# A change to a kernel

A Trainium2 kernel in raw Bass. Each change is traced through the code before it is run; then its result is given, and at the end why.

## The inputs

From the reference program:

~~~python
kernel_name = 'mk_prb_d1_jaxref_r4_513f70'
~~~

The reference program's inputs, by name, type and shape:

~~~text
L0_attn_x: float32 [1, 2048, 512]
L0_attn_slope_rate: float32 [16, 1, 1]
L0_attn_W_qkvu: float32 [2048, 512]
L0_attn_W_out: float32 [512, 512]
L0_ffn_w_router: float32 [512]
L0_ffn_wq: float32 [512, 2048]
L0_ffn_bq: float32 [2048]
L0_ffn_wk: float32 [512, 1024]
L0_ffn_bk: float32 [1024]
L0_ffn_wv: float32 [512, 1024]
L0_ffn_bv: float32 [1024]
L0_ffn_wo: float32 [2048, 512]
L0_ffn_w_gate: float32 [512, 2048]
L0_ffn_w_up: float32 [512, 2048]
L0_ffn_w_down: float32 [2048, 512]
L0_ffn_ln1_w: float32 [512]
L0_ffn_ln2_w: float32 [512]
~~~

## The kernel

This version passes the check below. Parts that the changes do not touch are left out, as marked.

~~~python
import concourse.bass as bass
from concourse import mybir
from contextlib import ExitStack
P = 128
N_TOK, DM = 2048, 512
NH, DH = 16, 32
NK = DM // P
GROUP = 256
G = N_TOK // GROUP
CH = GROUP // P
N_TILES = N_TOK // P
SEL = N_TOK // 8
NS = SEL // P
FH, FKV, FD = 16, 8, 128
NPROJ = 8
PER_SLOT = NPROJ // CH
XT_AHEAD = 4
LN_AHEAD = 5
NX = 3
NBASE = 6
def build(nc, x, WT, WoT, s_hid, s_row, s_head, w_router, wq, bq, wk, bk, wv, bv, wo, w_gate, w_up,
          w_down, ln1, ln2, rope, scores, out):
    f32, f32r, bf16, i32 = mybir.dt.float32, mybir.dt.float32r, mybir.dt.bfloat16, mybir.dt.int32
    ALU, ACT = mybir.AluOpType, mybir.ActivationFunctionType
    V, S, T, Q = nc.vector, nc.scalar, nc.tensor, nc.gpsimd
# ... lines 26 to 31 left out
    with ctx:
        def sb(name, shape, dt=f32, c=ctx):
            return c.enter_context(nc.sbuf_tensor(name, shape, dt))
# ... lines 35 to 39 left out
        XX = sb("XX", [P, 2 * NX, DM])
        small = sb("small", [P, 200])
        taken = [0]
        def col(n):
            taken[0] += n
            assert taken[0] <= 200
            return small[:, taken[0] - n:taken[0]]
# ... lines 47 to 50 left out
        score_all, n_ge, n_gt, n_eq, rank, chosen, place, before = (col(N_TILES) for _ in range(8))
        stats = sb("stats", [P, NX, 6])
        mv = sb("mv", [P, NX, 2])
# ... lines 54 to 64 left out
        KT, QT, UT = (sb(n, [P, 2, NK, GROUP], f32, ca) for n in ("KT", "QT", "UT"))
        VT = sb("VT", [P, 2, CH, DM], f32, ca)
        BASE = sb("BASE", [P, NBASE, DM], f32, ca)
# ... lines 68 to 72 left out
        DEC = sb("DEC", [P, NH, P], f32, ca)
        QD = sb("QD", [P, NK, P], f32, ca)
        KD = sb("KD", [P, DM], f32, ca)
        A = sb("A", [P, NH, P], f32, ca)
        state, state_dec, kv_new = (sb(n, [P, NK, P], f32, ca) for n in ("state", "state_dec", "kv_new"))
        BM = sb("BM", [P, P], f32, ca)
# ... lines 79 to 82 left out
        X, XN = XX[:, 0:NX, :], XX[:, NX:, :]
# ... lines 84 to 101 left out
        CS = sb("CS", [P, 2, SEL], f32, cb)
# ... lines 103 to 110 left out
        ao = sb("ao", [P, NS, DM], f32, cb)
# ... lines 112 to 114 left out
        SM, PR = (sb(n, [P, 2, 3 * P], f32, cb) for n in ("SM", "PR"))
        PN = sb("PN", [P, 2, 3 * P], f32, cb)
# ... lines 117 to 119 left out
        cb.close()
        hs, xsn, xs = XX[:, 0:NS, :], XX[:, NS:2 * NS, :], XX[:, 2 * NS:, :]
        top, ntop, psum_, pinv = (fsmall[:, 4 * n:4 * n + 4].rearrange("p (a b) -> p a b", a=2) for n in range(4))
        sel_score, gate, sumsq, sd_s, r_s = (fsmall[:, 16 + 2 * n:18 + 2 * n] for n in range(5))
        def wide(w):
            return lambda i: w.rearrange("(k p) n -> p k n", p=P)[:, :, i * DM:(i + 1) * DM]
        def tall(w):
            return lambda i: w.rearrange("(h p) n -> p h n", p=P)[:, 4 * i:4 * i + 4, :]
# ... lines 128 to 134 left out
        PT_AT, PV_AT, WO_AT = 2, 3, 4
        STEPS = FH + WO_AT
        units_of_step = {1: (10,), 2: (11,), 3: (12,), 5: (13,), 7: (14,), 9: (15,)}
        def kq_unit(h):
            return 9 + h // 2 if h >= 4 else 6
        def kq_count(u):
            return sum(units[n][0][0] != "V" for n in range(u + 1))
# ... lines 142 to 145 left out
        B = [ctx.enter_context(nc.psum_tensor(f"bank{i}", [P, 512], f32)) for i in range(8)]
        def score_bank(N, half, b):
            return B[2 + b] if half and N >= N_TILES - CH else B[b]
        def xt_bank(M):
            return B[6] if M == 1 else B[5]
        def tiles4(ap):
            return ap.rearrange("p (k m) -> p k m", k=4)
        def sems(names):
            return [ctx.enter_context(nc.semaphore(n)) for n in names.split()]
        class Chain:
            def __init__(self, eng, done):
                self.eng, self.done, self.n = eng, done, 0
            def link(self, ins):
                self.n += 1
                ins.then_inc(self.done, 1)
                self.eng.wait_ge(self.done, self.n)
        x_in = sems("x_in_0 x_in_1 x_in_2")
        const_in, sbc_in, score_out = sems("const_in sbc_in score_out")
        w_raw = sems("w_raw_k w_raw_q w_raw_v w_raw_u w_raw_o")
        stored = sems("stored_even stored_odd")
        raw_in = sems("raw_in_even raw_in_odd")
        part_in, picked, scattered = sems("part_in picked scattered")
        consts, slopes_ok, iota_ok, masks_ok, tok_ok, lag_ok = sems("consts slopes_ok iota_ok masks_ok tok_ok lag_ok")
        decays_ok, dec_ok, bm_ok, causal_ok = sems("decays_ok dec_ok bm_ok causal_ok")
        w_hi, w_lo, w_lo_pool = sems("w_hi w_lo w_lo_pool")
        var_ok, sd_ln_ok, xn_ok, score_ok, base_ok = sems("var_ok sd_ln_ok xn_ok score_ok base_ok")
        xt_ps, xt_hi, xt_lo, proj_ps, proj_sb = sems("xt_ps xt_hi xt_lo proj_ps proj_sb")
        k_hi, q_hi, k_lo, q_lo, q_dec, kt_ps, k_dec = sems("k_hi q_hi k_lo q_lo q_dec kt_ps k_dec")
        s_ps, masked, inter_ps, kv_ps, kv_masked, pv_ps = sems("s_ps masked inter_ps kv_ps kv_masked pv_ps")
        state_dk, state_ok, uo_ok, sq_ok, uo_hi, uo_lo = sems("state_dk state_ok uo_ok sq_ok uo_hi uo_lo")
        rms_ps, sd_o_ok, out_ps, final_ok = sems("rms_ps sd_o_ok out_ps final_ok")
        compared, tied, counted = sems("compared tied counted")
        rank_ok, cnt_ps, oh_ok, idx_ps, idx_ok = sems("rank_ok cnt_ps oh_ok idx_ps idx_ok")
        dve_chain, pool_chain = sems("dve_chain pool_chain")
        fw_hi, fw_lo = sems("fw_hi fw_lo")
        var_s_ok, sd_s_ok, hs_ok, ht_ps, tab_ps = sems("var_s_ok sd_s_ok hs_ok ht_ps tab_ps")
        cs_ok, ht_hi, ht_lo = sems("cs_ok ht_hi ht_lo")
        unit_ps, unit_b, staged_ok, unit_hi, unit_lo = sems("unit_ps unit_b staged_ok unit_hi unit_lo")
        sc_ps, sm_ok, exp_ok, pn_ok, pt_ps, pt_hi, pt_lo = sems("sc_ps sm_ok exp_ok pn_ok pt_ps pt_hi pt_lo")
        ot_ps, ot_hi, ot_lo, wo_ps, gate_ok = sems("ot_ps ot_hi ot_lo wo_ps gate_ok")
        g_ps, u_ps, sg_ok, mt_ok, mt_hi, mt_lo = sems("g_ps u_ps sg_ok mt_ok mt_hi mt_lo")
        down_ps, delta_ok = sems("down_ps delta_ok")
        def last_use(b):
            if b < 0:
                return unit_ps, 0
            k, i = order[b][0], int(order[b][1])
            if k in "KVQ":
                return unit_ps, [u for u, (name, _) in enumerate(units) if name == order[b]][-1] + 1
            return {"O": (wo_ps, 4 * i + 4), "G": (g_ps, 2 * i + 2), "U": (u_ps, 2 * i + 2),
                    "D": (down_ps, i + 1)}[k]
        def proj_tiles(N):
            group = N // CH + 1
            return [NPROJ * group + PER_SLOT * (N % CH) + i for i in range(PER_SLOT)] if group < G else []
        slots_of_chunks = range(-CH, N_TILES)
        block = ctx.enter_context(nc.Block())
        @block.sync
        def _(sp):
            def load_x(M):
                if M >= NX:
                    sp.wait_ge(base_ok, M - NX + 1)
                sp.dma_start(X[:, M % NX, :], x_t[M]).then_inc(x_in[M % NX], 16)
            def load_block(b):
                k = order[b]
                if b >= 2:
                    sp.wait_ge(fw_hi, b - 1), sp.wait_ge(fw_lo, b - 1)
                sp.dma_start(raw[b % 2][:], source[k[0]](int(k[1]))).then_inc(raw_in[b % 2], 16)
            def store(N):
                sp.wait_ge(final_ok, N + 1)
                sp.dma_start(out_t[N], BASE[:, N % NBASE, :]).then_inc(stored[N % 2], 16)
# ... lines 215 to 225 left out
            for N in slots_of_chunks:
                M = N + LN_AHEAD
# ... lines 228 to 240 left out
                if N == N_TILES - CH:
# ... lines 242 to 244 left out
                    sp.wait_ge(counted, N_TILES)
                    sp.dma_start(bqk[:, 0:FKV], bk).then_inc(part_in, 16)
                    sp.dma_start(bqk[:, FKV:], bq).then_inc(part_in, 16)
                    sp.dma_start(ln12[:, 0, :], ln1).then_inc(part_in, 16)
                    sp.dma_start(ln12[:, 1, :], ln2).then_inc(part_in, 16)
                    sp.dma_start(bvb[:], bv.partition_broadcast(P)).then_inc(part_in, 16)
                    load_block(2)
            store(N_TILES - 2)
# ... lines 253 to 259 left out
        def _(act):
            def weights_hi(n):
                act.wait_ge(w_raw[n], 16)
                q = (1, 0, 2, 3, 0)[n]
                dst, src = (Wh[:, :, q * DM:(q + 1) * DM], raw_qkvu[n]) if n < 4 else (Woh[:], raw_wo)
                S.activation(dst, src, ACT.Copy).then_inc(w_hi, 1)
            def ln_sd(first, count):
                act.wait_ge(var_ok, first + count), act.wait_ge(consts, 1)
                s = first % NX
                S.activation(sd_ln[:, s:s + count], mv[:, s:s + count, 1], ACT.Sqrt, bias=eps_ln)\
                    .then_inc(sd_ln_ok, count)
            def xt_high(M):
                act.wait_ge(xt_ps, M + 1)
                act.wait_ge(proj_ps, NPROJ * max(M // CH - 1, 0))
                bank = xt_bank(M)
                S.activation(xTh[:, M // CH % 2, :, M % CH * P:(M % CH + 1) * P], tiles4(bank[:]), ACT.Copy)\
                    .then_inc(xt_hi, 1)
            def evacuate(tile):
# ... lines 278 to 293 left out
                else:
                    dst = {"K": KT, "Q": QT, "U": UT}[name][:, g % 2, 2 * j:2 * j + 2, :].rearrange("p k m -> p (k m)")
                S.activation(dst, B[2 + tile % 2][:], ACT.Silu if name in "KQ" else ACT.Copy).then_inc(proj_sb, 1)
            def k_high(N):
                act.wait_ge(proj_sb, NPROJ * (N // CH) + 2)
                act.wait_ge(s_ps, 2 * N), act.wait_ge(k_lo, N)
                cols = slice(N % CH * P, (N % CH + 1) * P)
                S.activation(kh[:], KT[:, N // CH % 2, :, cols], ACT.Copy).then_inc(k_hi, 1)
            def q_high(N, half):
                act.wait_ge(proj_sb, NPROJ * (N // CH) + 4), act.wait_ge(bm_ok, 1)
                act.wait_ge(s_ps, 2 * N + half), act.wait_ge(q_lo, 2 * N + half)
                cols = slice(N % CH * P, (N % CH + 1) * P)
                for r in range(4):
                    rows = slice(DH * r, DH * r + DH)
                    ins = S.activation(QBh[rows, :, r, :], QT[rows, N // CH % 2, 2 * half:2 * half + 2, cols], ACT.Copy)
                ins.then_inc(q_hi, 1)
            def count_marks(tiles):
                for n in tiles:
                    act.wait_ge(compared, n + 1)
                    S.activation(above_me[n % 2], above_me[n % 2], ACT.Copy, accum_out=n_ge[:, n:n + 1])\
                        .then_inc(counted, 1)
            def rms_sd(N):
                act.wait_ge(rms_ps, N + 1)
                act.wait_ge(final_ok, N)
                S.activation(sd_o, B[7][:, 0:1], ACT.Sqrt, scale=1.0 / DM, bias=eps_rms).then_inc(sd_o_ok, 1)
            def decay_tables(part):
                act.wait_ge(iota_ok, 3), act.wait_ge(lag_ok, 1), act.wait_ge(slopes_ok, 1)
                for h in range(part * NH // 2, (part + 1) * NH // 2):
                    S.activation(DEC[:, h, :], lag, ACT.Exp, scale=nshead[:, h:h + 1])
                if part:
                    for k in range(NK):
                        S.activation(QD[:, k, :], ahead, ACT.Exp, scale=nshid[:, k:k + 1])
                    S.activation(bdec, shid, ACT.Exp, scale=-float(P))
                    S.activation(KD[:], KD[:], ACT.Exp, scale=age).then_inc(decays_ok, 1)
            def block_hi(b):
                act.wait_ge(raw_in[b % 2], 16 * (b // 2 + 1))
                act.wait_ge(*last_use(b - 3))
                S.activation(whi[b % 3][:], raw[b % 2][:], ACT.Copy).then_inc(fw_hi, 1)
            act.wait_ge(consts, 1)
            S.activation(sd_ln[:, NX - 1:NX], eps_ln, ACT.Sqrt)
# ... lines 334 to 339 left out
            for N in slots_of_chunks:
                tiles = proj_tiles(N)
                M = N + LN_AHEAD
# ... lines 343 to 369 left out
                    weights_hi(3)
                if N + XT_AHEAD < N_TILES and N != -1:
                    xt_high(N + XT_AHEAD)
                if tiles and N != -1:
                    evacuate(tiles[2])
                if N == -2:
                    weights_hi(4)
                count_marks(rank_in.get((N, 2), ()))
                if N >= N_TILES - CH:
                    block_hi(N - (N_TILES - CH))
                if N >= 0:
                    act.wait_ge(uo_ok, N + 1)
                    act.wait_ge(rms_ps, N)
                    S.activation(sq[:], tiles4(B[4][:]), ACT.Square).then_inc(sq_ok, 1)
                    act.wait_ge(out_ps, N), act.wait_ge(uo_lo, N)
                    S.activation(uoh[:], uo[:], ACT.Copy).then_inc(uo_hi, 1)
                if tiles:
                    evacuate(tiles[3])
            def norm_sd(n, func_input, scale, bias):
                S.activation(sd_s, func_input, ACT.Sqrt, scale=scale, bias=bias).then_inc(sd_s_ok, 1)
            def hidden_high(n):
                act.wait_ge(ht_ps, n + 1), act.wait_ge(part_in, 16 * 5)
                if n:
                    act.wait_ge(unit_ps, len(units))
                else:
                    act.wait_ge(kt_ps, N_TILES - 1), act.wait_ge(k_lo, N_TILES)
                    act.wait_ge(q_lo, 2 * N_TILES)
                for k in range(NK):
                    ins = S.activation(HTh[:, k, :], B[k // 2][:, (k % 2) * SEL:(k % 2 + 1) * SEL], ACT.Copy,
                                       scale=ln12[:, n, k:k + 1])
                    if k % 2:
                        ins.then_inc(ht_hi, 1)
            def unit_bias(u):
                k, p = units[u]
                if k[0] == "V":
                    return
                act.wait_ge(unit_ps, u + 1)
                if u >= 2:
                    act.wait_ge(staged_ok, u - 1)
                for i in range(2):
                    head = 4 * int(k[1]) + 2 * p + i + (FKV if k[0] == "Q" else 0)
                    ins = S.activation(qb[:, u % 2, i, :], B[u % 2][:, i * SEL:(i + 1) * SEL], ACT.Identity,
                                       bias=bqk[:, head:head + 1])
                ins.then_inc(unit_b, 1)
            def unit_dst(u, part):
                k, p = units[u]
                i = int(k[1])
                if k[0] == "V":
                    return (Vh, Vl)[part][:, p, i * DM:(i + 1) * DM]
                dst = ((KRh, KRl) if k[0] == "K" else (QRh, QRl))[part]
                return dst[:, 4 * i + 2 * p:4 * i + 2 * p + 2, :].rearrange("p h m -> p (h m)")
            def unit_high(u):
                act.wait_ge(staged_ok, u + 1)
                S.activation(unit_dst(u, 0), staged[:, u % 2, :], ACT.Copy).then_inc(unit_hi, 1)
            act.wait_ge(var_s_ok, 1)
            norm_sd(0, mv[:, 0:NS, 1], 1.0, eps_ln)
            rms_sd(N_TILES - 1)
            act.wait_ge(var_s_ok, 2)
            norm_sd(1, sumsq, 1.0 / DM, eps_rms)
            hidden_high(0)
            block_hi(2)
            for u in range(before_heads):
                unit_bias(u)
                if u:
                    unit_high(u - 1)
                if u % 2:
                    block_hi(u // 2 + 3)
            unit_high(before_heads - 1)
            S.activation(gate, sel_score, ACT.Exp, scale=-1.0).then_inc(gate_ok, 1)
            for h in range(STEPS):
                for u in units_of_step.get(h - 1, ()):
                    unit_high(u)
                if h < FH:
                    act.wait_ge(sm_ok, h + 1)
                    if h >= 2:
                        act.wait_ge(pn_ok, h - 1)
                    for t, cols in ((0, slice(0, P)), (1, slice(P, 3 * P))):
                        ins = S.activation(PR[:, h % 2, cols], SM[:, h % 2, cols], ACT.Exp, scale=float(FD) ** -0.5,
                                           bias=ntop[:, h % 2, t:t + 1], accum_out=psum_[:, h % 2, t:t + 1])
                    ins.then_inc(exp_ok, 1)
                p, g = h - PT_AT, h - PV_AT
                if 0 <= p < FH:
                    act.wait_ge(pt_ps, p + 1)
                    if p >= 2:
                        act.wait_ge(ot_ps, p - 1)
                    S.activation(PTh[:, p % 2, :], B[4][:, 0:3 * P], ACT.Copy).then_inc(pt_hi, 1)
                if 0 <= g < FH:
                    act.wait_ge(ot_ps, g + 1)
                    if g >= 2:
                        act.wait_ge(wo_ps, g - 1)
                    S.activation(OTh[:, g % 2, :], B[5][:, 0:SEL], ACT.Copy).then_inc(ot_hi, 1)
                for u in units_of_step.get(h, ()):
                    unit_bias(u)
                if h in split_after:
                    block_hi(block_of[split_after[h]])
            block_hi(14)
            act.wait_ge(var_s_ok, 3)
            norm_sd(2, sumsq, 1.0 / DM, eps_rms)
            hidden_high(1)
            for j in range(4):
                for p in range(2):
                    m = 2 * j + p
                    act.wait_ge(g_ps, m + 1)
                    if m >= 2:
                        act.wait_ge(mt_ok, m - 1)
                    S.activation(sg[:, m % 2, :], B[m % 2][:], ACT.Silu).then_inc(sg_ok, 1)
                block_hi(block_of[f"G{j}"] + 3) if block_of[f"G{j}"] + 3 < len(order) else None
                for p in range(2):
                    m = 2 * j + p
                    act.wait_ge(mt_ok, m + 1)
                    S.activation(QRh[:, 2 * m:2 * m + 2, :].rearrange("p h m -> p (h m)"), staged[:, m % 2, :],
                                 ACT.Copy).then_inc(mt_hi, 1)
                for b in range(block_of[f"G{j}"] + 4, (block_of[f"G{j + 1}"] if j < 3 else len(order)) + 3):
                    if b < len(order):
                        block_hi(b)
        @block.vector
        def _(dve):
            ch = Chain(dve, dve_chain)
            V.memset(eps_ln, 1e-5)
            V.memset(ones1, 1.0)
            V.memset(eps_rms, 1e-6).then_inc(consts, 1)
            def ln_stats(M):
                s = M % NX
                dve.wait_ge(x_in[s], 16 * (M // NX + 1))
                dve.wait_ge(xn_ok, max(M - NX + 1, 0))
                ch.link(V.bn_stats(stats[:, s, :], X[:, s, :]))
                V.bn_aggr(mv[:, s, :], stats[:, s, :]).then_inc(var_ok, 1)
            def ln_norm(M):
                s = M % NX
                dve.wait_ge(sd_ln_ok, M + 1)
                ch.link(V.reciprocal(rstd[:, s:s + 1], sd_ln[:, s:s + 1]))
                if M >= NX:
                    dve.wait_ge(xt_ps, M - NX + 1), dve.wait_ge(base_ok, M - NX + 1)
                V.tensor_scalar(XN[:, s, :], X[:, s, :], mv[:, s, 0:1], rstd[:, s:s + 1], ALU.subtract,
                                ALU.mult).then_inc(xn_ok, 1)
            def router(M):
                dve.wait_ge(const_in, 64), dve.wait_ge(xn_ok, M + 1)
                V.tensor_tensor_reduce(out=kv_new[:].rearrange("p k m -> p (k m)"), in0=XN[:, M % NX, :], in1=wr_b[:],
                                       scale=1.0, scalar=0.0, op0=ALU.mult, op1=ALU.add,
                                       accum_out=score_all[:, M:M + 1]).then_inc(score_ok, 1)
            def xt_low(M):
                at = slice(M % CH * P, (M % CH + 1) * P)
                dve.wait_ge(xt_hi, M + 1)
                V.tensor_tensor(xTl[:, M // CH % 2, :, at], tiles4(xt_bank(M)[:]), xTh[:, M // CH % 2, :, at].bitcast(f32),
                                ALU.subtract).then_inc(xt_lo, 1)
            def weights_lo(n):
                dve.wait_ge(w_hi, n + 1)
                q = (1, 0, 2, 3, 0)[n]
                dst, hi, src = (Wl[:, :, q * DM:(q + 1) * DM], Wh[:, :, q * DM:(q + 1) * DM], raw_qkvu[n]) \
                    if n < 4 else (Wol[:], Woh[:], raw_wo)
                V.tensor_tensor(dst, src, hi.bitcast(f32), ALU.subtract).then_inc(w_lo, 1)
            def compare(tiles):
                for n in tiles:
# ... lines 523 to 532 left out
                    V.scalar_tensor_tensor(out=ties[:, n * P:(n + 1) * P], in0=s_bc[:, n * P:(n + 1) * P], scalar=me,
                                           in1=below[:], op0=ALU.is_equal, op1=ALU.mult,
                                           accum_out=n_eq[:, n:n + 1]).then_inc(tied, 1)
            def choose_tokens():
                dve.wait_ge(counted, N_TILES), dve.wait_ge(tied, N_TILES)
                ch.link(V.tensor_tensor(rank, n_ge, n_eq, ALU.add))
                V.tensor_scalar(chosen, rank, float(SEL), None, ALU.is_lt)
                V.tensor_scalar(chosen_b[:], rank, float(SEL), None, ALU.is_lt).then_inc(rank_ok, 1)
            def place_tokens():
                dve.wait_ge(cnt_ps, 1), dve.wait_ge(rank_ok, 1)
                ch.link(V.tensor_copy(n_gt, B[5][:, N_TILES:2 * N_TILES]))
                ch.link(V.tensor_tensor_scan(before, n_gt, n_ge, 0.0, ALU.add, ALU.bypass))
                ch.link(V.tensor_tensor(before, before, n_gt, ALU.subtract))
                ch.link(V.tensor_tensor(place, B[5][:, 0:N_TILES], before, ALU.add))
                ch.link(V.tensor_scalar(n_eq, chosen, -float(N_TOK), float(N_TOK), ALU.mult, ALU.add))
                ch.link(V.tensor_tensor(place, place, n_eq, ALU.add))
                for n in range(N_TILES):
                    ins = V.tensor_scalar(one_hot[:, n, :], slots[:], place[:, n:n + 1], None, ALU.is_equal)
                ins.then_inc(oh_ok, 1)
            def token_indices():
                dve.wait_ge(idx_ps, 1)
                ch.link(V.tensor_copy(idx_f[:], B[5][:, 0:2 * NS]))
                for t in range(NS):
                    ins = V.scalar_tensor_tensor(out=idx[:, t:t + 1], in0=idx_f[:, 2 * t + 1:2 * t + 2],
                                                 scalar=float(P), in1=idx_f[:, 2 * t:2 * t + 1], op0=ALU.mult,
                                                 op1=ALU.add)
                ins.then_inc(idx_ok, 1)
            def q_low(N, half):
                dve.wait_ge(q_hi, 2 * N + half + 1), dve.wait_ge(s_ps, 2 * N + half)
                cols = slice(N % CH * P, (N % CH + 1) * P)
                for r in range(4):
                    rows = slice(DH * r, DH * r + DH)
                    ins = V.tensor_tensor(QBl[rows, :, r, :], QT[rows, N // CH % 2, 2 * half:2 * half + 2, cols],
                                          QBh[rows, :, r, :].bitcast(f32), ALU.subtract)
                ins.then_inc(q_lo, 1)
            def mask(N, half):
                dve.wait_ge(s_ps, 2 * N + half + 1), dve.wait_ge(pv_ps, N), dve.wait_ge(dec_ok, 1)
                for b in range(2):
                    heads = slice(8 * half + 4 * b, 8 * half + 4 * b + 4)
                    V.tensor_tensor(A[:, heads, :], tiles4(score_bank(N, half, b)[:]), DEC[:, heads, :], ALU.mult)\
                        .then_inc(masked, 1)
            def state_part(N):
                dve.wait_ge(kv_ps, N + 1), dve.wait_ge(bm_ok, 1)
                dve.wait_ge(score_ok, min(N + LN_AHEAD + 1, N_TILES)), dve.wait_ge(state_ok, N)
                V.tensor_tensor(kv_new[:], tiles4(B[6][:]), BM[:].unsqueeze(1).to_broadcast([P, NK, P]), ALU.mult)\
                    .then_inc(kv_masked, 1)
            def final(N):
                dve.wait_ge(out_ps, N + 1), dve.wait_ge(sd_o_ok, N + 1)
                ch.link(V.reciprocal(r_o, sd_o))
                dve.wait_ge(base_ok, N + 1)
                V.scalar_tensor_tensor(out=BASE[:, N % NBASE, :], in0=B[7][:], scalar=r_o, in1=BASE[:, N % NBASE, :],
                                       op0=ALU.mult, op1=ALU.add).then_inc(final_ok, 1)
            for M in range(CH):
                ln_stats(M)
# ... lines 587 to 595 left out
            V.tensor_scalar(nshead, shead, -1.0, None, ALU.mult)
            V.tensor_scalar(nshid, shid, -1.0, None, ALU.mult).then_inc(slopes_ok, 1)
            dve.wait_ge(iota_ok, 3)
            V.tensor_scalar(lag, lag, 0.0, None, ALU.max).then_inc(lag_ok, 1)
# ... lines 600 to 609 left out
            for N in slots_of_chunks:
                M = N + LN_AHEAD
# ... lines 612 to 619 left out
                if 0 <= N < N_TILES - 1:
                    dve.wait_ge(kt_ps, N + 1), dve.wait_ge(kv_ps, N)
                    V.tensor_tensor(kdec[:], B[5][:], KD[:], ALU.mult).then_inc(k_dec, 1)
                if 0 <= N < N_TILES - 1:
                    q_low(N, 1)
# ... lines 625 to 648 left out
                if N == -1:
                    dve.wait_ge(decays_ok, 1), dve.wait_ge(masks_ok, 3)
                    V.tensor_tensor(DEC[:], DEC[:], tri[:].unsqueeze(1).to_broadcast([P, NH, P]), ALU.mult)\
                        .then_inc(dec_ok, 1)
                compare(rank_in.get((N, 2), ()))
                if N >= 0:
                    at = slice(N % CH * P, (N % CH + 1) * P)
                    dve.wait_ge(pv_ps, N + 1), dve.wait_ge(uo_hi, N), dve.wait_ge(uo_lo, N)
                    V.tensor_tensor(uo[:], tiles4(B[4][:]), UT[:, N // CH % 2, :, at], ALU.mult).then_inc(uo_ok, 1)
            dve.wait_ge(picked, 16 * 2 * NS)
            def normed(n, src):
                for t in range(NS):
                    ins = V.tensor_tensor_reduce(out=hs[:, t, :], in0=src[:, t, :], in1=src[:, t, :], scale=1.0,
                                                 scalar=0.0, op0=ALU.mult, op1=ALU.add, accum_out=sumsq[:, t:t + 1])
                ins.then_inc(var_s_ok, 1)
                dve.wait_ge(sd_s_ok, n + 2)
                ch.link(V.reciprocal(r_s, sd_s))
                for t in range(NS):
                    ins = V.tensor_scalar(hs[:, t, :], src[:, t, :], r_s[:, t:t + 1], None, ALU.mult)
                ins.then_inc(hs_ok, 1)
            def hidden_low(n):
                for k in range(NK):
                    dve.wait_ge(ht_hi, NK // 2 * n + k // 2 + 1)
                    V.scalar_tensor_tensor(out=HTl[:, k, :], in0=B[k // 2][:, (k % 2) * SEL:(k % 2 + 1) * SEL],
                                           scalar=ln12[:, n, k:k + 1], in1=HTh[:, k, :].bitcast(f32), op0=ALU.mult,
                                           op1=ALU.subtract).then_inc(ht_lo, 1)
            def low_of(dst, src, high, done):
                V.tensor_tensor(dst, src, high.bitcast(f32), ALU.subtract).then_inc(done, 1)
            for t in range(NS):
                ch.link(V.bn_stats(stats[:, t, :], xs[:, t, :]))
            for t in range(NS):
                ins = V.bn_aggr(mv[:, t, :], stats[:, t, :])
            ins.then_inc(var_s_ok, 1)
            dve.wait_ge(sd_s_ok, 1)
            ch.link(V.reciprocal(r_s, sd_s))
            for t in range(NS):
                ch.link(V.tensor_scalar(xsn[:, t, :], xs[:, t, :], mv[:, t, 0:1], r_s[:, t:t + 1], ALU.subtract,
                                        ALU.mult))
            normed(0, xsn)
            final(N_TILES - 1)
            hidden_low(0)
            dve.wait_ge(final_ok, N_TILES), dve.wait_ge(stored[0], 8 * N_TILES), dve.wait_ge(stored[1], 8 * N_TILES)
            for t in range(NS):
                ch.link(V.tensor_tensor_reduce(out=ao[:, t, :], in0=xsn[:, t, :], in1=wr_b[:], scale=1.0, scalar=0.0,
                                               op0=ALU.mult, op1=ALU.add, accum_out=sel_score[:, t:t + 1]))
            dve.wait_ge(tab_ps, 1)
            V.tensor_copy(CS[:].rearrange("p a m -> p (a m)"), B[2][:]).then_inc(cs_ok, 1)
            def stage(u):
                k, p = units[u]
                if u >= 2:
                    dve.wait_ge(unit_hi, u - 1), dve.wait_ge(unit_lo, u - 1)
                if k[0] == "V":
                    dve.wait_ge(unit_ps, u + 1), dve.wait_ge(part_in, 16 * 5)
                    i = int(k[1])
                    V.tensor_tensor(staged[:, u % 2, :], B[u % 2][:], bvb[:, i * DM:(i + 1) * DM], ALU.add)\
                        .then_inc(staged_ok, 1)
                    return
                dve.wait_ge(unit_b, kq_count(u)), dve.wait_ge(cs_ok, 1)
                dve.wait_ge(staged_ok, u)
                both = qb[:, u % 2]
                half = P // 2
                V.tensor_tensor(rope1[:], both, CS[:, 0, :].unsqueeze(1).to_broadcast([P, 2, SEL]), ALU.mult)
                for a, b in ((0, half), (half, 0)):
                    ins = V.tensor_tensor(rope2[a:a + half], both[b:b + half],
                                          CS[b:b + half, 1, :].unsqueeze(1).to_broadcast([half, 2, SEL]), ALU.mult)
                ch.link(ins)
                V.tensor_tensor(staged[:, u % 2, :].rearrange("p (a m) -> p a m", a=2), rope1[:], rope2[:],
                                ALU.add).then_inc(staged_ok, 1)
            def unit_low(u):
                k, p = units[u]
                i = int(k[1])
                dve.wait_ge(unit_hi, u + 1)
                if k[0] == "V":
                    low_of(Vl[:, p, i * DM:(i + 1) * DM], staged[:, u % 2, :], Vh[:, p, i * DM:(i + 1) * DM], unit_lo)
                else:
                    hi, lo = (KRh, KRl) if k[0] == "K" else (QRh, QRl)
                    heads = slice(4 * i + 2 * p, 4 * i + 2 * p + 2)
                    low_of(lo[:, heads, :], staged[:, u % 2, :].rearrange("p (a m) -> p a m", a=2), hi[:, heads, :],
                           unit_lo)
# ... lines 728 to 733 left out
            for h in range(STEPS):
                if h < FH:
                    dve.wait_ge(sc_ps, h + 1)
                    if h >= 2:
                        dve.wait_ge(exp_ok, h - 1)
                    for t, cols in ((0, slice(0, P)), (1, slice(P, 3 * P))):
                        ins = V.tensor_tensor_reduce(out=SM[:, h % 2, cols], in0=B[2 + h % 2][:, cols], in1=causal[:, cols],
                                                     scale=1.0, scalar=-3.0e38, op0=ALU.add, op1=ALU.max,
                                                     accum_out=top[:, h % 2, t:t + 1])
                    ch.link(ins)
                    V.tensor_scalar(ntop[:, h % 2, :], top[:, h % 2, :], -(float(FD) ** -0.5), None, ALU.mult)\
                        .then_inc(sm_ok, 1)
                for u in units_of_step.get(h - 1, ()):
                    unit_low(u)
                n = h - 1
                if 0 <= n < FH:
                    dve.wait_ge(exp_ok, n + 1)
                    if n >= 2:
                        dve.wait_ge(pt_ps, n - 1)
                    ch.link(V.reciprocal(pinv[:, n % 2, :], psum_[:, n % 2, :]))
                    for t, cols in ((0, slice(0, P)), (1, slice(P, 3 * P))):
                        ins = V.tensor_scalar(PN[:, n % 2, cols], PR[:, n % 2, cols], pinv[:, n % 2, t:t + 1], None,
                                              ALU.mult)
                    ins.then_inc(pn_ok, 1)
                p, g = h - PT_AT, h - PV_AT
                if 0 <= p < FH:
                    dve.wait_ge(pt_hi, p + 1)
                    if p >= 2:
                        dve.wait_ge(ot_ps, p - 1)
                    low_of(PTl[:, p % 2, :], B[4][:, 0:3 * P], PTh[:, p % 2, :], pt_lo)
                if 0 <= g < FH:
                    dve.wait_ge(ot_hi, g + 1)
                    if g >= 2:
                        dve.wait_ge(wo_ps, g - 1)
                    low_of(OTl[:, g % 2, :], B[5][:, 0:SEL], OTh[:, g % 2, :], ot_lo)
                for u in units_of_step.get(h, ()):
                    stage(u)
            dve.wait_ge(gate_ok, 1)
            ch.link(V.tensor_scalar(gate, gate, 1.0, None, ALU.add))
            ch.link(V.reciprocal(gate, gate))
            dve.wait_ge(wo_ps, FH)
            for t in range(NS):
                ins = V.tensor_copy(ao[:, t, :], B[6 + t][:])
            ch.link(ins)
            for t in range(NS):
                ins = V.tensor_tensor(xs[:, t, :], xsn[:, t, :], ao[:, t, :], ALU.add)
            ch.link(ins)
            normed(1, xs)
            hidden_low(1)
            for j in range(4):
                for p in range(2):
                    m = 2 * j + p
                    dve.wait_ge(sg_ok, m + 1), dve.wait_ge(u_ps, m + 1)
                    if m >= 2:
                        dve.wait_ge(mt_hi, m - 1), dve.wait_ge(mt_lo, m - 1)
                    V.tensor_tensor(staged[:, m % 2, :], sg[:, m % 2, :], B[2 + m % 2][:], ALU.mult)\
                        .then_inc(mt_ok, 1)
                for p in range(2):
                    m = 2 * j + p
                    dve.wait_ge(mt_hi, m + 1)
                    low_of(QRl[:, 2 * m:2 * m + 2, :], staged[:, m % 2, :].rearrange("p (a m) -> p a m", a=2),
                           QRh[:, 2 * m:2 * m + 2, :], mt_lo)
            dve.wait_ge(down_ps, 4)
            for t in range(NS):
                ins = V.tensor_tensor(ao[:, t, :], B[6 + t][:], ao[:, t, :], ALU.add)
            ch.link(ins)
            for t in range(NS):
                V.tensor_scalar(hs[:, t, :], ao[:, t, :], gate[:, t:t + 1], None, ALU.mult).then_inc(delta_ok, 1)
        @block.gpsimd
        def _(pool):
            Q.iota(lag, pattern=[[1, P]], base=0, channel_multiplier=-1, allow_small_or_imprecise_dtypes=True)\
                .then_inc(iota_ok, 1)
            Q.iota(ahead, pattern=[[1, P]], base=1, channel_multiplier=0, allow_small_or_imprecise_dtypes=True)\
                .then_inc(iota_ok, 1)
            Q.iota(age, pattern=[[0, 1]], base=1 - P, channel_multiplier=1, allow_small_or_imprecise_dtypes=True)\
                .then_inc(iota_ok, 1)
            Q.memset(ident[:], 0.0).then_inc(pool_chain, 1)
            Q.memset(tri[:], 1.0).then_inc(pool_chain, 1)
            Q.memset(below[:], 1.0).then_inc(pool_chain, 1)
            Q.memset(above[:], 1.0).then_inc(pool_chain, 1)
            Q.memset(ones_sq[:], 1.0)
            pool.wait_ge(pool_chain, 4)
            Q.affine_select(out=ident[:], in_=ident[:], compare_op=ALU.not_equal, fill=1.0, base=0,
                            pattern=[[-1, P]], channel_multiplier=1).then_inc(masks_ok, 1)
# ... lines 818 to 828 left out
            def base(M):
                pool.wait_ge(xn_ok, M + 1)
                if M >= NBASE:
                    pool.wait_ge(stored[M % 2], 16 * ((M - NBASE) // 2 + 1))
                elif M == NBASE - 1:
                    pool.wait_ge(decays_ok, 1)
                Q.tensor_tensor(BASE[:, M % NBASE, :], X[:, M % NX, :], XN[:, M % NX, :], ALU.add)\
                    .then_inc(base_ok, 1)
            def weights_lo(n):
                pool.wait_ge(w_hi, n + 1)
                Q.tensor_tensor(Wl[:, :, n * DM:(n + 1) * DM], raw_qkvu[n], Wh[:, :, n * DM:(n + 1) * DM].bitcast(f32),
                                ALU.subtract).then_inc(w_lo_pool, 1)
            def q_decayed(N):
                pool.wait_ge(inter_ps, N), pool.wait_ge(decays_ok, 1), pool.wait_ge(proj_sb, NPROJ * (N // CH) + 4)
                Q.tensor_tensor(qdec[:], QT[:, N // CH % 2, :, N % CH * P:(N % CH + 1) * P], QD[:], ALU.mult)\
                    .then_inc(q_dec, 1)
            def state_decayed(N):
                pool.wait_ge(state_ok, N), pool.wait_ge(bm_ok, 1)
                Q.tensor_tensor(state_dec[:], state[:], bdec.unsqueeze(2).to_broadcast([P, NK, P]), ALU.mult)\
                    .then_inc(state_dk, 1)
            def new_state(N):
                pool.wait_ge(kv_masked, N + 1), pool.wait_ge(state_dk, N + 1)
                Q.tensor_tensor(state[:], kv_new[:], state_dec[:], ALU.add).then_inc(state_ok, 1)
            def k_low(N):
                pool.wait_ge(k_hi, N + 1)
                Q.tensor_tensor(kl[:], KT[:, N // CH % 2, :, N % CH * P:(N % CH + 1) * P], kh[:].bitcast(f32),
                                ALU.subtract).then_inc(k_lo, 1)
            def uo_low(N):
                pool.wait_ge(uo_hi, N + 1), pool.wait_ge(out_ps, N)
                Q.tensor_tensor(uol[:], uo[:], uoh[:].bitcast(f32), ALU.subtract).then_inc(uo_lo, 1)
            def gather():
                pool.wait_ge(idx_ok, 1)
                for t in range(NS):
                    for dst, src in ((xs[:, t, :], x), (tab[:, t * 2 * FD:(t + 1) * 2 * FD], rope)):
                        Q.indirect_dma_start(out=dst, out_offset=None, in_=src,
                                             in_offset=bass.IndirectOffsetOnAxis(ap=idx[:, t:t + 1], axis=0))\
                            .then_inc(picked, 16)
            def block_lo(b):
                pool.wait_ge(fw_hi, b + 1)
                pool.wait_ge(*last_use(b - 3))
                Q.tensor_tensor(wlo[b % 3][:], raw[b % 2][:], whi[b % 3][:].bitcast(f32), ALU.subtract)\
                    .then_inc(fw_lo, 1)
# ... lines 871 to 903 left out
            for t in range(NS):
                pool.wait_ge(delta_ok, t + 1)
                Q.indirect_dma_start(out=out, out_offset=bass.IndirectOffsetOnAxis(ap=idx[:, t:t + 1], axis=0),
                                     in_=hs[:, t, :], in_offset=None, compute_op=ALU.add).then_inc(scattered, 16)
            pool.wait_ge(scattered, 16 * NS)
        @block.tensor
        def _(pe):
            def split_matmuls(dst, lhs, rhs, first, last):
                (lh, ll), (rh, rl) = lhs, rhs
                T.matmul(dst, lh, rh, start=first, stop=False)
                T.matmul(dst, lh, rl, start=False, stop=False)
                return T.matmul(dst, ll, rh, start=False, stop=last)
            def transposed(M):
                pe.wait_ge(xn_ok, M + 1), pe.wait_ge(masks_ok, 1)
                if M >= 2:
                    pe.wait_ge(xt_lo, M), pe.wait_ge(k_dec, max(M - XT_AHEAD + 1, 0))
                for k in range(NK):
                    ins = T.transpose(xt_bank(M)[:, k * P:(k + 1) * P], XN[:, M % NX, k * P:(k + 1) * P], ident[:])
                ins.then_inc(xt_ps, 1)
            def nothing(step):
                pass
# ... lines 925 to 955 left out
            def score(N, half):
                pe.wait_ge(k_hi, N + 1), pe.wait_ge(q_hi, 2 * N + half + 1)
                pe.wait_ge(k_lo, N + 1), pe.wait_ge(q_lo, 2 * N + half + 1)
                if half and N >= N_TILES - CH:
                    pe.wait_ge(masked, 4 * N), pe.wait_ge(proj_sb, NPROJ * G)
                else:
                    pe.wait_ge(masked, 4 * N + 2 * half)
                for b in range(2):
                    j = 2 * half + b
                    ins = split_matmuls(score_bank(N, half, b)[:], (kh[:, j, :], kl[:, j, :]),
                                        [q[:, b].rearrange("p r m -> p (r m)") for q in (QBh, QBl)], True, True)
                ins.then_inc(s_ps, 1)
            def rms(N, step):
                if step == 2:
                    pe.wait_ge(sq_ok, N + 1), pe.wait_ge(final_ok, N), pe.wait_ge(consts, 1)
                if step % 3 == 2:
                    k = step // 3
                    ins = T.matmul(B[7][:, 0:1], sq[:, k, :], ones1, start=k == 0, stop=k == NK - 1)
                    if k == NK - 1:
                        ins.then_inc(rms_ps, 1)
            def project_out(N):
                pe.wait_ge(uo_hi, N + 1), pe.wait_ge(uo_lo, N + 1), pe.wait_ge(sd_o_ok, N + 1), pe.wait_ge(w_lo, 3)
                for k in range(NK):
                    ins = split_matmuls(B[7][:], (uoh[:, k, :], uol[:, k, :]), (Woh[:, k, :], Wol[:, k, :]),
                                        k == 0, k == NK - 1)
                ins.then_inc(out_ps, 1)
            def inside(N, step):
                if step == 2:
                    pe.wait_ge(masked, 4 * N + 4)
                if step % 3 == 2:
                    j = step // 3
                    for r in range(4):
                        h = 4 * j + r
                        ins = T.matmul(B[4][DH * r:DH * r + DH, j * P:(j + 1) * P],
                                       VT[:, N // CH % 2, N % CH, DH * h:DH * h + DH], A[:, h, :], start=False,
                                       stop=True, skip_group_check=True)
                    if j == NK - 1:
                        ins.then_inc(pv_ps, 1)
            transposed(0)
            transposed(1)
            for N in slots_of_chunks:
# ... lines 997 to 1030 left out
                if N == N_TILES - 1:
                    pe.wait_ge(oh_ok, 1)
                    for t in range(NS):
                        for n in range(N_TILES):
                            ins = T.matmul(B[5][:, 2 * t:2 * t + 2], one_hot[:, n, t * P:(t + 1) * P], tok2[:, n, :],
# ... lines 1036 to 1050 left out
                    transposed(N + XT_AHEAD)
                if tiles:
                    project(tiles[2], lambda step: inside(N, step))
                    project(tiles[3])
                else:
                    for step in range(3 * NK):
                        inside(N, step)
            for step in range(3 * NK):
                rms(N_TILES - 1, step)
            project_out(N_TILES - 1)
            def block_ready(b):
                pe.wait_ge(fw_hi, b + 1), pe.wait_ge(fw_lo, b + 1)
            def hidden_transposed(n):
                pe.wait_ge(hs_ok, n + 1)
                pe.wait_ge(masked, 4 * N_TILES)
                if n == 0:
                    pe.wait_ge(final_ok, N_TILES)
                for k in range(NK):
                    for t in range(NS):
                        at = (k % 2) * SEL + t * P
                        ins = T.transpose(B[k // 2][:, at:at + P], hs[:, t, k * P:(k + 1) * P], ident[:])
                ins.then_inc(ht_ps, 1)
            def pair(bank, b, p):
                for i in range(2):
                    cols = slice((2 * p + i) * P, (2 * p + i + 1) * P)
                    for k in range(NK):
                        ins = split_matmuls(bank[:, i * SEL:(i + 1) * SEL], (whi[b % 3][:, k, cols], wlo[b % 3][:, k, cols]),
                                            (HTh[:, k, :], HTl[:, k, :]), k == 0, k == NK - 1)
                return ins
            def unit(u):
                k, p = units[u]
                b = block_of[k]
                block_ready(b)
                if u >= 2:
                    if units[u - 2][0][0] == "V":
                        pe.wait_ge(staged_ok, u - 1)
                    else:
                        pe.wait_ge(unit_b, kq_count(u - 2))
                if k[0] == "V":
                    for n in range(NK):
                        rows = slice(p * P, (p + 1) * P)
                        ins = split_matmuls(B[u % 2][:], (HTh[:, n, rows], HTl[:, n, rows]),
                                            (whi[b % 3][:, n, :], wlo[b % 3][:, n, :]), n == 0, n == NK - 1)
                else:
                    ins = pair(B[u % 2], b, p)
                ins.then_inc(unit_ps, 1)
            pe.wait_ge(picked, 16 * 2 * NS), pe.wait_ge(masked, 4 * N_TILES)
            for half in range(2):
                for t in range(NS):
                    at = half * SEL + t * P
                    ins = T.transpose(B[2][:, at:at + P], tab[:, t * 2 * FD + half * P:t * 2 * FD + (half + 1) * P],
# ... lines 1102 to 1107 left out
            for h in range(STEPS):
                if h < FH:
                    kv = h // (FH // FKV)
                    pe.wait_ge(unit_lo, kq_unit(h)), pe.wait_ge(cs_ok, 1)
                    if h >= 2:
# ... lines 1113 to 1121 left out
                p = h - PT_AT
                if 0 <= p < FH:
                    pe.wait_ge(pn_ok, p + 1), pe.wait_ge(pt_lo, p)
                    for n in range(3):
                        ins = T.transpose(B[4][:, n * P:(n + 1) * P], PN[:, p % 2, n * P:(n + 1) * P], ident[:])
                    ins.then_inc(pt_ps, 1)
                g = h - PV_AT
                if 0 <= g < FH:
                    kv = g // (FH // FKV)
                    cols = slice(kv * FD, (kv + 1) * FD)
                    pe.wait_ge(pt_lo, g + 1), pe.wait_ge(ot_lo, g)
# ... lines 1133 to 1137 left out
                if g >= 0:
# ... lines 1139 to 1141 left out
                    pe.wait_ge(ot_lo, g + 1)
                    for t in range(NS):
                        rows = slice(t * P, (t + 1) * P)
                        ins = split_matmuls(B[6 + t][:], (OTh[:, g % 2, rows], OTl[:, g % 2, rows]),
                                            (whi[b % 3][:, g % 4, :], wlo[b % 3][:, g % 4, :]), g == 0, g == FH - 1)
                    ins.then_inc(wo_ps, 1)
            hidden_transposed(1)
            pe.wait_ge(ht_hi, NK), pe.wait_ge(ht_lo, 2 * NK)
            def gate_up(j):
                for k, done, first in (("G", g_ps, 0), ("U", u_ps, 2)):
                    b = block_of[f"{k}{j}"]
                    block_ready(b)
                    for p in range(2):
                        m = 2 * j + p
                        if m >= 2:
                            pe.wait_ge(sg_ok if k == "G" else mt_ok, m - 1)
                        ins = pair(B[first + m % 2], b, p)
                        ins.then_inc(done, 1)
            def down(j):
                b = block_of[f"D{j}"]
                block_ready(b)
                pe.wait_ge(mt_hi, 2 * j + 2), pe.wait_ge(mt_lo, 2 * j + 2)
                if j == 0:
                    pe.wait_ge(hs_ok, 2)
                for i in range(4):
                    for t in range(NS):
                        rows = slice(t * P, (t + 1) * P)
                        ins = split_matmuls(B[6 + t][:], (QRh[:, 4 * j + i, rows], QRl[:, 4 * j + i, rows]),
                                            (whi[b % 3][:, i, :], wlo[b % 3][:, i, :]), j == 0 and i == 0,
                                            j == 3 and i == 3)
                ins.then_inc(down_ps, 1)
            for k in order[block_of["G0"]:]:
                if k[0] == "G":
                    gate_up(int(k[1]))
                elif k[0] == "D":
                    down(int(k[1]))
_NAMES = ("w_router", "wq", "bq", "wk", "bk", "wv", "bv", "wo", "w_gate", "w_up", "w_down")
def kernel(**inputs):
    import numpy as np
    import concourse.bacc as bacc
    from concourse.bass_utils import run_bass_kernel_spmd as run
    W = {k: np.asarray(v) for k, v in inputs.items()}
    slopes = W["L0_attn_slope_rate"].reshape(NH)
    per_feature = np.repeat(slopes, DH)
    tile_major = lambda a, n: a.reshape(n, P).T
# ... lines 1187 to 1195 left out
    }
    data["bq"], data["bk"] = tile_major(data["bq"], FH), tile_major(data["bk"], FKV)
    data = {"in_" + k: np.ascontiguousarray(v) for k, v in data.items()}
    nc = bacc.Bacc("TRN2", target_bir_lowering=False, num_devices=1)
    args = {n[3:]: nc.dram_tensor(n, a.shape, mybir.dt.from_np(a.dtype), kind="ExternalInput").ap()
            for n, a in data.items()}
    scores = nc.dram_tensor("scores", [N_TOK], mybir.dt.float32).ap()
    out = nc.dram_tensor("out", [N_TOK, DM], mybir.dt.float32, kind="ExternalOutput").ap()
# ... lines 1204 to 1207 left out
~~~

## The check

Each version is built for the chip and then run in the instruction-level simulator with its race detector on. The run must end, and the outputs must be finite and agree with the reference within bounds. A version can fail by a data race, a semaphore race, a deadlock, NaN or inf, wrong values, a read of memory that it has not written, or a refusal by the build. The simulator fills memory that was never written with NaN and refuses most reads of bytes that still belong to an earlier tile. The race detector takes semaphore waits and drains, with what follows from them, as order. Queue order serves between TensorE's matmuls and transposes, except in the row-tile case below; on another engine it does not order a compute instruction's write after an earlier compute instruction's read, whatever the distance. It also counts as data races, when nothing orders them, two engines on one PSUM bank and 32-partition quadrant, reads included; two matmuls from different row tiles of one tiling mode into one bank and quadrant; and two Pool instructions in which different Q7 cores both read or both write the same 16 partitions, the cores being counted from each operand's start partition. A wait on an engine's compute instruction covers its earlier compute instructions. Most reads of SBUF or PSUM bytes last written under another tensor's name are refused, padding included.

## Change 1, to the kernel above

~~~diff
--- before.py
+++ after.py
@@ -183,7 +183,7 @@
         unit_ps, unit_b, staged_ok, unit_hi, unit_lo = sems("unit_ps unit_b staged_ok unit_hi unit_lo")
         sc_ps, sm_ok, exp_ok, pn_ok, pt_ps, pt_hi, pt_lo = sems("sc_ps sm_ok exp_ok pn_ok pt_ps pt_hi pt_lo")
         ot_ps, ot_hi, ot_lo, wo_ps, gate_ok = sems("ot_ps ot_hi ot_lo wo_ps gate_ok")
-        g_ps, u_ps, sg_ok, mt_ok, mt_hi, mt_lo = sems("g_ps u_ps sg_ok mt_ok mt_hi mt_lo")
+        ao_ok, g_ps, u_ps, sg_ok, mt_ok, mt_hi, mt_lo = sems("ao_ok g_ps u_ps sg_ok mt_ok mt_hi mt_lo")
         down_ps, delta_ok = sems("down_ps delta_ok")
         def last_use(b):
             if b < 0:
@@ -388,13 +388,14 @@
             def norm_sd(n, func_input, scale, bias):
                 S.activation(sd_s, func_input, ACT.Sqrt, scale=scale, bias=bias).then_inc(sd_s_ok, 1)
             def hidden_high(n):
-                act.wait_ge(ht_ps, n + 1), act.wait_ge(part_in, 16 * 5)
+                act.wait_ge(part_in, 16 * 5)
                 if n:
                     act.wait_ge(unit_ps, len(units))
                 else:
                     act.wait_ge(kt_ps, N_TILES - 1), act.wait_ge(k_lo, N_TILES)
                     act.wait_ge(q_lo, 2 * N_TILES)
                 for k in range(NK):
+                    act.wait_ge(ht_ps, NK // 2 * n + k // 2 + 1)
                     ins = S.activation(HTh[:, k, :], B[k // 2][:, (k % 2) * SEL:(k % 2 + 1) * SEL], ACT.Copy,
                                        scale=ln12[:, n, k:k + 1])
                     if k % 2:
@@ -462,9 +463,12 @@
                     unit_bias(u)
                 if h in split_after:
                     block_hi(block_of[split_after[h]])
-            block_hi(14)
             act.wait_ge(var_s_ok, 3)
             norm_sd(2, sumsq, 1.0 / DM, eps_rms)
+            for t in range(NS):
+                ins = S.activation(ao[:, t, :], B[6 + t][:], ACT.Copy)
+            ins.then_inc(ao_ok, 1)
+            block_hi(14)
             hidden_high(1)
             for j in range(4):
                 for p in range(2):
@@ -675,15 +679,17 @@
             def low_of(dst, src, high, done):
                 V.tensor_tensor(dst, src, high.bitcast(f32), ALU.subtract).then_inc(done, 1)
             for t in range(NS):
-                ch.link(V.bn_stats(stats[:, t, :], xs[:, t, :]))
+                ins = V.bn_stats(stats[:, t, :], xs[:, t, :])
+            ch.link(ins)
             for t in range(NS):
                 ins = V.bn_aggr(mv[:, t, :], stats[:, t, :])
             ins.then_inc(var_s_ok, 1)
             dve.wait_ge(sd_s_ok, 1)
             ch.link(V.reciprocal(r_s, sd_s))
             for t in range(NS):
-                ch.link(V.tensor_scalar(xsn[:, t, :], xs[:, t, :], mv[:, t, 0:1], r_s[:, t:t + 1], ALU.subtract,
-                                        ALU.mult))
+                ins = V.tensor_scalar(xsn[:, t, :], xs[:, t, :], mv[:, t, 0:1], r_s[:, t:t + 1], ALU.subtract,
+                                      ALU.mult)
+            ch.link(ins)
             normed(0, xsn)
             final(N_TILES - 1)
             hidden_low(0)
@@ -773,10 +779,7 @@
             ch.link(V.reciprocal(gate, gate))
             dve.wait_ge(wo_ps, FH)
             for t in range(NS):
-                ins = V.tensor_copy(ao[:, t, :], B[6 + t][:])
-            ch.link(ins)
-            for t in range(NS):
-                ins = V.tensor_tensor(xs[:, t, :], xsn[:, t, :], ao[:, t, :], ALU.add)
+                ins = V.tensor_tensor(xs[:, t, :], xsn[:, t, :], B[6 + t][:], ALU.add)
             ch.link(ins)
             normed(1, xs)
             hidden_low(1)
@@ -793,7 +796,7 @@
                     dve.wait_ge(mt_hi, m + 1)
                     low_of(QRl[:, 2 * m:2 * m + 2, :], staged[:, m % 2, :].rearrange("p (a m) -> p a m", a=2),
                            QRh[:, 2 * m:2 * m + 2, :], mt_lo)
-            dve.wait_ge(down_ps, 4)
+            dve.wait_ge(down_ps, 4), dve.wait_ge(ao_ok, 1)
             for t in range(NS):
                 ins = V.tensor_tensor(ao[:, t, :], B[6 + t][:], ao[:, t, :], ALU.add)
             ch.link(ins)
@@ -1069,7 +1072,8 @@
                     for t in range(NS):
                         at = (k % 2) * SEL + t * P
                         ins = T.transpose(B[k // 2][:, at:at + P], hs[:, t, k * P:(k + 1) * P], ident[:])
-                ins.then_inc(ht_ps, 1)
+                    if k % 2:
+                        ins.then_inc(ht_ps, 1)
             def pair(bank, b, p):
                 for i in range(2):
                     cols = slice((2 * p + i) * P, (2 * p + i + 1) * P)
@@ -1162,7 +1166,7 @@
                 block_ready(b)
                 pe.wait_ge(mt_hi, 2 * j + 2), pe.wait_ge(mt_lo, 2 * j + 2)
                 if j == 0:
-                    pe.wait_ge(hs_ok, 2)
+                    pe.wait_ge(hs_ok, 2), pe.wait_ge(ao_ok, 1)
                 for i in range(4):
                     for t in range(NS):
                         rows = slice(t * P, (t + 1) * P)
~~~

### Trace

**Step 1, hunks in order.**
- Semaphore list: `ao_ok` is added.
- `hidden_high`: one wait `ht_ps >= n+1` becomes a wait per k, `NK // 2 * n + k // 2 + 1`; banks 0 and 1, `HTh`.
- ACT after the heads: `block_hi(14)` moves behind `norm_sd(2, ...)`, and two Copies from `B[6 + t]` into `ao` are added, the second with `ao_ok`.
- DVE: the bn_stats links and the `xsn` links become one link each.
- DVE: the copy to `ao` goes; `xs = xsn + B[6 + t]` reads PSUM directly.
- DVE tail: `ao_ok >= 1` is added before the final add.
- `hidden_transposed`: `ht_ps` is incremented after each odd k.
- `down(0)`: `ao_ok >= 1` is added.

**Step 2, semaphore supply.** The printed names come to about 110 with the new one. The core has 256, of which some are reserved; space is no issue. The tuple has seven names and the string has seven, in the same order.

**Step 3, ht_ps arithmetic.** NK = 4. Call n=0 increments after k=1 and k=3, giving 1 and 2; call n=1 gives 3 and 4. ACT waits at n=0 for 1,1,2,2 and at n=1 for 2+0+1 = 3,3,4,4. Each value means that bank k//2 is complete, because k=0,1 go to bank 0 and k=2,3 to bank 1. Can ACT read a bank that PE still writes? At value 1, PE writes only bank 1 while ACT reads bank 0, so the banks differ. No stale count from call 0 satisfies 3.

**Step 4, buffers behind the earlier start.** `HTh` sits in the region reused from the first phase. Does value 1 give less order than the old full value? The PE waits `hs_ok`, `masked`, `final_ok` all stand before the first transpose, and all earlier PE work precedes it, so the first increment carries the same order against older accesses. The remaining ACT waits (`kt_ps`, `k_lo`, `q_lo`, or `unit_ps` for n=1) stay. `hidden_low` reads bank k//2 only after `ht_hi` counts that pair (1,1,2,2, then 3,3,4,4); ACT has then left that bank. Order against the two engines holds.

**Step 5, reuse of hs.** `normed(1, xs)` overwrites `hs`, which the n=0 transposes read. DVE passed `ht_hi >= 2` in `hidden_low(0)`; ACT raised that after `ht_ps >= 2`, the last transpose. Closed by the `ht_hi` wait at k=2.

**Step 6, merged links.** NS = 2. `bn_stats` for t=0 and t=1 writes separate slices, and neither reads the other. The link waits on t=1, which covers t=0, so both `bn_aggr` reads are ordered. The `xsn` writes go to XX slots 2 and 3 and read slots 4 and 5, without overlap. The link on the second precedes `normed(0, xsn)`. `r_s` and `mv` were settled by the reciprocal's link. Older uses of `stats` slot 1 lie behind many earlier DVE links. Nothing is exposed.

**Step 7, xs from PSUM.** `V.tensor_tensor(xs[:, t, :], xsn[:, t, :], B[6 + t][:], ALU.add)` has one PSUM input, [128, 512] fp32, and an SBUF output. The Trainium skill's page on PSUM allows VectorE one tensor input from PSUM, so it is legal. RAW: `dve.wait_ge(wo_ps, FH)` with FH = 16 follows the last accumulation in both banks. Old readers of `xs` (bn_stats, the `xsn` op) are linked long before. The link after t=1 orders `normed(1, xs)`.

**Step 8, ACT copy into ao.** Is it after wo and apart from DVE on banks 6 and 7? `var_s_ok` counts 1 (bn_aggr), 2 (normed 0), 3 (normed 1). ACT waits for 3. DVE raises 3 after its linked xs adds, so its reads of banks 6 and 7 are over, and `wo_ps` 16 follows transitively. DVE then touches SBUF, banks 0 and 1, and banks 2 and 3 in the gate loop; PE touches banks 0 to 3 until `down(0)`. The PSUM page's rule is by bank and quadrant, and these differ. Earlier writer of `ao`: the `sel_score` reduce, linked on DVE before `var_s_ok` 3. So WAW is ordered.

**Step 9, who overwrites banks 6 and 7.** `down(0)` starts with start=True there. It now waits `hs_ok >= 2` for the DVE read and `ao_ok >= 1` for the ACT read; the increment on t=1 covers t=0. Later down calls follow in queue order. The last DVE add waits `down_ps >= 4` and `ao_ok >= 1`: it reads initialized `ao` and complete banks. The value is wo result plus down result, as before; the fp32 Copy preserves it.

**Step 10, block_hi(14) moved.** Could `var_s_ok` 3 need block 14? It needs `wo_ps` 16. With 8 K/V heads and 16 Q/O heads in blocks of four, attention takes 2+2+4+4 = 12 blocks; the old `block_hi(14)` also waited on `last_use(11)` before any `g_ps` or `u_ps` could rise, so block 11 must be an attention block. Block 14 itself could be attention only if `order` were mixed with MLP blocks ahead of it; `order[block_of["G0"]:]` is run by a loop that knows only G, U and D, so attention lies before G0, and with 12 blocks G0 is 12. PE, DVE and `gate_ok` reach `wo_ps` 16 without block 14. `fw_hi` stays in order: 14 here, then `block_of["G0"] + 3` = 15.

Sync waits on `fw_hi` for later loads and Pool waits in `block_lo(14)`; neither holds printed work needed for `var_s_ok` 3. The Pool lines between are left out, so nothing is claimed of them. ACT then reaches `hidden_high(1)`, whose `ht_ps` 3 needs only `hs_ok` 2, raised after `sd_s_ok` 3 from the earlier `norm_sd(2)`. No cycle appears. `down(0)`'s wait on `ao_ok` is on an ACT instruction ahead of all MLP work.

**Step 11, remaining small items.** `sd_s` rewritten by `norm_sd(2)`: DVE's previous reciprocal precedes `var_s_ok` 3. `part_in` still stands before the first `ln12` read. Unprinted users of `ht_ps` cannot be checked; a lower bound would only matter if one meant the full set.

**Step 12, weighing.** Every changed order closes on a printed wait. The riskiest new access is ACT's read of banks 6 and 7 into `ao`; `act.wait_ge(var_s_ok, 3)` closes it in front, and `pe.wait_ge(ao_ok, 1)` in `down(0)` behind. The forecast is a pass.

Verdict before the run: it passes the check (chance of passing: 92 in 100).

### Result

The version passed the check.

## Why change 1 passed

A near version failed with a data race:

~~~text
PsumBankConflict: PSUM bank conflict (core 0): Activation READ(bank6) and the earlier DVE READ(bank6) both use PSUM bank 6, partitions 0-31, and nothing orders them: the earlier instruction is DVE instruction #729 and engine Activation is only synchronized with DVE instructions through #726.
Prior Instruction I-2973 : DVE TensorTensor wait:S[wo_ps]>=16 out=[dt.float32@XX_set+2048:[[3072, 128], [1, 512]]] in=[dt.float32@XX_set+1024:[[3072, 128], [1, 512]], dt.float32@bank6_set:[[512, 128], [1, 512]]] op=AluOpType.add 
[cut]
~~~

From that version to this one:

~~~diff
--- before.py
+++ after.py
@@ -464,10 +464,9 @@
                 if h in split_after:
                     block_hi(block_of[split_after[h]])
-            act.wait_ge(wo_ps, FH)
+            act.wait_ge(var_s_ok, 3)
+            norm_sd(2, sumsq, 1.0 / DM, eps_rms)
             for t in range(NS):
                 ins = S.activation(ao[:, t, :], B[6 + t][:], ACT.Copy)
             ins.then_inc(ao_ok, 1)
-            act.wait_ge(var_s_ok, 3)
-            norm_sd(2, sumsq, 1.0 / DM, eps_rms)
             block_hi(14)
             hidden_high(1)
~~~

The change makes two engines read banks 6 and 7: DVE in `V.tensor_tensor(xs[:, t, :], xsn[:, t, :], B[6 + t][:], ALU.add)` and ACT in the Copy into `ao`. Both become ready at `wo_ps` 16, so that wait alone cannot separate them.

The line that does is `act.wait_ge(var_s_ok, 3)`. DVE raises the third count in `normed(1, xs)`, after `ch.link(ins)` on the second add, so both DVE reads have ended. On the far side, `down(0)` waits `hs_ok` 2 and `ao_ok` 1 before it overwrites the banks, and the last DVE add waits `down_ps` 4 and `ao_ok` 1.

The near version had `act.wait_ge(wo_ps, FH)` in front of the Copies and the `var_s_ok` wait behind them. Its message names the pair: ACT's read of bank6 against DVE instruction #729, the add that waits on `wo_ps`, with ACT ordered only through DVE #726.

The deciding rule is that two engines on one PSUM bank and quadrant need an order even when both only read. The check and the message state it, and the Trainium skill's page on PSUM reports read with read collisions as a real error on trn2. This version passed in the simulator; on a chip it was not run.

The trace in hindsight. Step 8 decided it, with step 9 closing the far side. One wording is false. Step 10 speaks of "a loop that knows only G, U and D": the printed loop branches on `"G"` and `"D"` only, and U blocks are handled inside `gate_up`. Step 10's placing of G0 at block 12 also rests on the left-out `order`, and step 4's remark on the region of `HTh` on a left-out declaration. The recounts hold: 110 semaphores, `ht_ps` waits 1,1,2,2 and 3,3,4,4, and 2+2+4+4 = 12 attention blocks. The pass settles, for the simulator, that moving `block_hi(14)` makes no cycle and that no unprinted user of `ht_ps` breaks.

To carry over. When a change lets a second engine read a PSUM bank that another engine also reads, look for a wait on the first reader's completion; a shared wait on the producer does not order the two reads.
